# A change to a kernel

A Trainium2 kernel in raw Bass. Each change is traced through the code before it is run; then its result is given, and at the end why.

## The kernel

This version passes the check below. Parts that the changes do not touch are left out, as marked.

~~~python
from contextlib import ExitStack
import concourse.bass as bass
from concourse import mybir
F32 = mybir.dt.float32
F32R = mybir.dt.float32r
ACT = mybir.ActivationFunctionType
ALU = mybir.AluOpType
AX_X = mybir.AxisListType.X
P = 128
EPS = 1e-6
GB = 4
TOK = GB * P
WARM_UP = 10
STAGE = 2
BLK = 32
def column_map(KD, KH):
    at, out = 0, {}
    for name, n in (("n1", KD), ("f1b", 2 * KD), ("bq", KD), ("bk", KD), ("bv", KD),
                    ("n2", KD), ("f2b", 2 * KD), ("b1", KH)):
        out[name] = (at, at + n)
        at += n
    return out
def split3(hi_a, lo_a, hi_b, lo_b):
    return ((hi_a, hi_b), (hi_a, lo_b), (lo_a, hi_b))
def wait_used(engine, sem, uses):
    if not isinstance(uses, int) or uses > 0:
        engine.wait_ge(sem, uses)
def group_pairs(engine, pairs, body):
    for p in range(2):
        body(p, p, 0)
    with engine.Fori(1, pairs - 1) as i:
        for p in range(2):
            body(2 * i + p, p, i)
    for p in range(2):
        body(2 * (pairs - 1) + p, p, pairs - 1)
def cond_block_kernel(nc, x, xT, cols, rows, condT, wqT, wkT, wq, wk, wvT, wp, f1w, f2w, w1, w2, out, x2):
    B, N, D = x.shape
    H = w1.shape[1]
    KD, KH = D // P, H // P
    GROUPS = B // GB
    PAIRS = GROUPS // 2
    SCALE = float(D) ** -0.5
    assert P // BLK == KD and N == P and KD == GB and D == TOK and KH % 4 == 0
    cmap = column_map(KD, KH)
    with ExitStack() as ctx:
        def tensor(stack, name, shape, dt=F32):
            return stack.enter_context(nc.sbuf_tensor(name, shape, dt))
        def sem(name):
            return ctx.enter_context(nc.semaphore(name))
        def sems(name, n):
            return [sem(f"{name}{i}") for i in range(n)]
        def keep(name, shape, dt=F32):
            return tensor(ctx, name, shape, dt)
        vecs = keep("vecs", [P, cols.shape[1]])
        ident = keep("ident", [P, P])
# ... lines 56 to 62 left out
        coef = keep("coef", [P, 2 * KD, GB])
        h_hi = [keep(f"h_hi{p}", [P, KD, TOK], F32R) for p in range(2)]
        h_lo = [keep(f"h_lo{p}", [P, KD, TOK], F32R) for p in range(2)]
        with ExitStack() as early:
            xT_in = tensor(early, "xT_in", [P, KD, TOK])
        with ExitStack() as early:
            x_norm = [tensor(early, f"x_norm{r}", [P, D]) for r in range(2)]
            h_mlp = [tensor(early, f"h_mlp{r}", [P, KD, P]) for r in range(2)]
        x_row = keep("x_row", [P, D])
        blocks = keep("blocks", [P, D // BLK, 2, BLK])
        h_half = keep("h_half", [P, P // BLK, KD, 2, BLK])
        stage = [keep(f"stage{r}", [P, D]) for r in range(STAGE)]
        with ExitStack() as early:
            wqT_sb, wkT_sb, wvT_sb, wp_sb = (tensor(early, n, [P, KD, D]) for n in ("wqT", "wkT", "wvT", "wp"))
            f1w_sb, f2w_sb = (tensor(early, n, [P, KD, 2 * D]) for n in ("f1w", "f2w"))
        with ExitStack() as early:
            wqT_lo, wkT_lo, wvT_lo, wp_lo = (tensor(early, n, [P, KD, D], F32R)
                                             for n in ("wqT_lo", "wkT_lo", "wvT_lo", "wp_lo"))
        w1_hi, w1_lo = keep("w1_hi", [P, KD, H], F32R), keep("w1_lo", [P, KD, H], F32R)
        with ExitStack() as attn:
            def own(name, shape, dt=F32):
                return tensor(attn, name, shape, dt)
            qk_hi, qk_lo, vp_hi, vp_lo = (own(n, [P, KD, D], F32R) for n in ("qk_hi", "qk_lo", "vp_hi", "vp_lo"))
            film1 = own("film1", [P, 2 * KD, B])
            attn_bias = own("attn_bias", [P, D])
            wk_bq, wq_bk, bq_bk_terms = (own(n, [P, KD]) for n in ("wk_bq", "wq_bk", "bq_bk_terms"))
            bq_bk = own("bq_bk", [P, 1])
            h = own("h", [P, KD, TOK])
            key_bias = own("key_bias", [P, TOK])
            v_hi, v_lo = own("v_hi", [P, GB, D], F32R), own("v_lo", [P, GB, D], F32R)
            probs = own("probs", [P, GB, P])
            top, exp_bias, den, rden = (own(n, [P, GB]) for n in ("top", "exp_bias", "den", "rden"))
            pT_hi, pT_lo = own("pT_hi", [P, TOK], F32R), own("pT_lo", [P, TOK], F32R)
            with ExitStack() as early:
                condT_sb = tensor(early, "condT", [P, KD, B])
                row_hi, row_lo = (tensor(early, n, [P, D], F32R) for n in ("row_hi", "row_lo"))
                bp_wide = tensor(early, "bp_wide", [P, D])
                one_plus = tensor(early, "one_plus", [P, 2, KD])
            g = own("g", [P, KD, TOK])
        w2_hi, w2_lo = keep("w2_hi", [P, KH, D], F32R), keep("w2_lo", [P, KH, D], F32R)
        act_full = [keep(f"act_full{r}", [P, TOK]) for r in range(2)]
        act_hi = [keep(f"act_hi{r}", [P, TOK], F32R) for r in range(2)]
        act_lo = [keep(f"act_lo{r}", [P, TOK], F32R) for r in range(2)]
        def bank(name, shape):
            return ctx.enter_context(nc.psum_tensor(name, shape, F32))
        ring = [bank(f"ring{r}", [P, D]) for r in range(4)]
        turn = [bank(f"turn{r}", [P, KD, P]) for r in range(2)]
        score = bank("score", [P, GB, P])
        pT = bank("pT", [P, TOK])
        vec = score[:].rearrange("p b t -> p (b t)")
        film_ps = pT[:].rearrange("p (j b) -> p j b", j=2 * KD)
        hidden = [vec, pT[:]]
        loads = ("vecs", "condT", "f1w_shift", "f2w", "bp", "b2", "bq_row", "bk_row")
        loaded = {n: sem("loaded_" + n) for n in loads}
        qk_loaded = sems("qk_loaded", KD)
        f1w_loaded = sems("f1w_loaded", KD)
        wq_loaded, wk_loaded = sem("wq_loaded"), sem("wk_loaded")
        ident_zero, ident_done, const_done, warmed = (
            sem(n) for n in ("ident_zero", "ident_done", "const_done", "warmed"))
        row_added, row_hi_done, row_lo_done = (sem(n) for n in ("row_added", "row_hi_done", "row_lo_done"))
        prod_full, prod_hi, prod_lo = (sems(n, KD) for n in ("prod_full", "prod_hi", "prod_lo"))
        vec_done, row_full, row_read = (sem(n) for n in ("vec_done", "row_full", "row_read"))
        film_full, film_read, one_plus_done, bq_bk_done = (
            sem(n) for n in ("film_full", "film_read", "one_plus_done", "bq_bk_done"))
        wv_loaded = sems("wv_loaded", KD)
        weights_hi, weights_lo = sem("weights_hi"), sem("weights_lo")
        ones_r_done = sem("ones_r_done")
        xT_loaded, rstd_hi_done, rstd_lo_done, diag_done, spread, x_scaled, h_done = (
            sem(n) for n in ("xT_loaded", "rstd_hi_done", "rstd_lo_done", "diag_done", "spread", "x_scaled", "h_done"))
        h_last_done = sem("h_last_done")
        x_loaded, stored = ([sems(f"{n}{p}_", GB) for p in range(2)] for n in ("x_loaded", "stored"))
        summed, eps_added, rstd_done, normed, biased = (
            sem(n) for n in ("summed", "eps_added", "rstd_done", "normed", "biased"))
        turn_full, modulated = sems("turn_full", 2), sems("modulated", 2)
        transposed, moved = sem("transposed"), sem("moved")
        coef_ready, h_hi_done, h_lo_done = sem("coef_ready"), sem("h_hi_done"), sem("h_lo_done")
        ring_full, ring_read = sems("ring_full", 4), sems("ring_read", 4)
        key_bias_done, v_hi_done, scored, top_done, bias_done, exp_done = (
            sem(n) for n in ("key_bias_done", "v_hi_done", "scored", "top_done", "bias_done", "exp_done"))
        pT_full, pT_hi_done, pT_read, rden_done = (sem(n) for n in ("pT_full", "pT_hi_done", "pT_read", "rden_done"))
        piece_loaded, piece_hi, pieces_split = sems("piece_loaded", STAGE), sem("piece_hi"), sem("pieces_split")
        hidden_full, hidden_read = sems("hidden_full", 2), sems("hidden_read", 2)
        act_hi_done, act_lo_done, act_used = sems("act_hi_done", 2), sems("act_lo_done", 2), sems("act_used", 2)
        total_full, total_read = sems("total_full", GB), sems("total_read", GB)
        xT_chunks = xT.rearrange("(k p) n -> p k n", p=P)
        x_groups, x2_groups, out_groups = (a.rearrange("(g b) t d -> g t b d", b=GB) for a in (x, x2, out))
        def col(name):
            a, b = cmap[name]
            return vecs[:, a:b]
        def tokens(b):
            return slice(b * P, (b + 1) * P)
        wqT_hi, wkT_hi, wvT_hi, wp_hi = h_hi[1], h_lo[1], v_hi, v_lo
        wq_sb, wk_sb, bk_row, bq_row = wqT_sb, wkT_sb, stage[0], stage[1]
        row_terms = key_bias
        diag_hi, diag_lo = pT_hi, pT_lo
        square = turn[1][:].rearrange("p k t -> p (k t)")
        def before_mlp(n):
            return isinstance(n, int) and n == GROUPS - 1
        def piece(w_1, w_2, t):
            if t < KH:
                return w_1[:, :, t * P:(t + 1) * P]
            return w_2[:, t - KH, :].rearrange("p (a n) -> p a n", a=KD)
        def pool_low(n):
            return () if w1_pieces(n) else range(KD // 2)
        def stage_of(t):
            return stage[t % STAGE][:].rearrange("p (a n) -> p a n", a=KD)
        W1_AT = {n: range(c * KH // 4, (c + 1) * KH // 4) for c, n in enumerate((0, 1, GROUPS - 2, GROUPS - 1))}
        def w1_pieces(n):
            return W1_AT.get(n, ()) if isinstance(n, int) else ()
        SUM_AT, NORM_AT, FILM_AT, SPLIT_AT = 3, (4, 9), (8, 13), (9, 14)
        MOVES = (P // BLK) ** 2
        def h_mlp_of(n, b):
            if isinstance(n, int) and n == 0:
                return h_mlp[b % 2][:].rearrange("p k (t s) -> p k t s", s=BLK)
            return h_half[:, :, :, b % 2, :].rearrange("p t k s -> p k t s")
        def h_part(part, b):
            return part[:, :, tokens(b)].rearrange("p k (t s) -> p k t s", s=BLK)
        block = ctx.enter_context(nc.Block())
        @block.sync
        def _(sp):
            def chunked(a):
                return a.rearrange("(k p) n -> p k n", p=P)
            def load(m, use_source, p, b):
                sp.dma_start(x_in[p][:, b, :], use_source[m][:, b, :]).then_inc(x_loaded[p][b], 16)
            def load_xT(n):
                sp.dma_start(xT_in[:], xT_chunks[:, :, bass.ds(TOK * n, TOK)]).then_inc(xT_loaded, 16)
            def load_piece(t):
                if t >= STAGE:
                    sp.wait_ge(pieces_split, t - STAGE + 1)
                if t < KH:
                    src = w1[:, t * P:(t + 1) * P].rearrange("(k p) n -> p k n", p=P)
                else:
                    src = w2[(t - KH) * P:(t - KH + 1) * P, :].rearrange("p (a n) -> p a n", a=KD)
                sp.dma_start(stage_of(t), src).then_inc(piece_loaded[t % STAGE], 16)
            sp.dma_start(condT_sb[:], chunked(condT)).then_inc(loaded["condT"], 16)
            for j in range(KD):
                sp.dma_start(f1w_sb[:, :, tokens(j)], chunked(f1w)[:, :, tokens(j)]).then_inc(f1w_loaded[j], 16)
            for k in range(KD):
                sp.dma_start(wqT_sb[:, k, :], wqT[tokens(k), :]).then_inc(qk_loaded[k], 16)
                sp.dma_start(wkT_sb[:, k, :], wkT[tokens(k), :]).then_inc(qk_loaded[k], 16)
            sp.dma_start(vecs[:], cols).then_inc(loaded["vecs"], 16)
            sp.dma_start(f1w_sb[:, :, D:2 * D], chunked(f1w)[:, :, D:2 * D]).then_inc(loaded["f1w_shift"], 16)
            for k in range(KD):
                sp.dma_start(wvT_sb[:, k, :], wvT[tokens(k), :]).then_inc(wv_loaded[k], 16)
                sp.dma_start(wp_sb[:, k, :], wp[tokens(k), :]).then_inc(wv_loaded[k], 16)
            for b in range(GB):
                load(0, x_groups, 0, b)
# ... lines 210 to 219 left out
            def attention(n, p, i):
                if not before_mlp(n):
                    sp.wait_ge(h_hi_done, GB * n + GB)
                    load_xT(n + 1)
                for t in w1_pieces(n):
                    load_piece(t)
                if isinstance(i, int) and n == GROUPS - 1:
                    for t in range(KH, KH + STAGE):
                        load_piece(t)
                for b in range(GB):
                    sp.wait_ge(ring_read[b], 3 * n + 3)
                    sp.dma_start(x2_groups[n][:, b, :], x_in[p][:, b, :]).then_inc(stored[p][b], 16)
                if isinstance(i, int) and n == GROUPS - 1:
                    for t in range(KH + STAGE, KH + 2 * STAGE):
                        load_piece(t)
                for b in range(GB):
                    sp.wait_ge(stored[p][b], 16 * i + 16)
                    if isinstance(i, int) and i == PAIRS - 1:
                        load(p, x2_groups, p, b)
                    else:
                        load(n + 2, x_groups, p, b)
            def move_half(n, half):
                sp.wait_ge(transposed, GB * n - GB + 2 * half + 2)
                for a in range(P // BLK):
                    for t in range(P // BLK):
                        sp.dma_start(h_half[a * BLK:(a + 1) * BLK, t],
                                     blocks[t * BLK:(t + 1) * BLK, a * KD:(a + 1) * KD]).then_inc(moved, 16)
# ... lines 247 to 272 left out
        def _(pool):
# ... lines 274 to 280 left out
            pool.wait_ge(const_done, 3)
            nc.gpsimd.tensor_copy(ones_r[:], probs[:, 0, :]).then_inc(ones_r_done, 1)
            pool.wait_ge(ident_done, 1)
            pool.wait_ge(ones_r_done, 1)
            def norm(m):
                pool.wait_ge(summed, GB * m + GB)
                nc.gpsimd.tensor_tensor(rstd[:], sumsq[:], eps_sum[:].broadcast_to([P, GB]),
                                        ALU.add).then_inc(eps_added, 1)
                pool.wait_ge(eps_added, m + 1)
                nc.gpsimd.tensor_tensor(rstd[:], rstd[:], minus_half[:].broadcast_to([P, GB]),
                                        ALU.pow).then_inc(rstd_done, 1)
            def diagonals(m):
# ... lines 293 to 296 left out
                nc.gpsimd.tensor_tensor(rstd_lo[:], rstd[:], rstd_hi[:].bitcast(F32),
                                        ALU.subtract).then_inc(rstd_lo_done, 1)
                for part, diag in ((rstd_hi, diag_hi), (rstd_lo, diag_lo)):
                    if part is rstd_lo:
# ... lines 301 to 304 left out
            def add_bias(p, row):
                for b in range(GB):
                    last = nc.gpsimd.tensor_tensor(x_in[p][:, b, :], x_in[p][:, b, :], row[:], ALU.add)
                last.then_inc(biased, 1)
            def split_piece(t):
                pool.wait_ge(piece_loaded[t % STAGE], 16 * (t // STAGE) + 16)
                nc.gpsimd.tensor_copy(piece(w1_hi, w2_hi, t), stage_of(t)).then_inc(piece_hi, 1)
                pool.wait_ge(piece_hi, t + 1)
                nc.gpsimd.tensor_tensor(piece(w1_lo, w2_lo, t), stage_of(t), piece(w1_hi, w2_hi, t).bitcast(F32),
                                        ALU.subtract).then_inc(pieces_split, 1)
            def h_low(m, p, k):
                pool.wait_ge(h_hi_done, KD * m + k + 1)
                nc.gpsimd.tensor_tensor(h_lo[p][:, k, :], h[:, k, :], h_hi[p][:, k, :].bitcast(F32),
                                        ALU.subtract).then_inc(h_lo_done, 1)
            def attention(n, p, i):
                norm(n + 1)
                if not before_mlp(n):
                    diagonals(n + 1)
                for t in w1_pieces(n):
                    split_piece(t)
                if before_mlp(n):
                    pool.wait_ge(normed, GB)
                add_bias(1 - p, b2_wide if before_mlp(n) else attn_bias)
                if not before_mlp(n):
                    for k in pool_low(n):
                        h_low(n + 1, 1 - p, k)
            def mlp(n, p, i):
                late = []
                if isinstance(n, int) and n == 0:
                    for b in range(GB):
                        pool.wait_ge(ring_read[b], 3 * GROUPS)
                    for t in range(KH, KH + KH // 2):
                        split_piece(t)
# ... lines 338 to 354 left out
        def _(pe):
            def product(bank_ap, steps, full):
                for t, (a, b) in enumerate(steps):
                    mm = pe.matmul(bank_ap, a, b, start=t == 0, stop=t == len(steps) - 1)
                if full is not None:
                    mm.then_inc(full, 1)
            def spread_rstd(m):
                pe.wait_ge(diag_done, 2 * m + 2)
                wait_used(pe, x_scaled, KD * m)
                rows_ps = turn[0][:].rearrange("p k t -> p (k t)")
                pe.matmul(rows_ps, ones_r[:], diag_hi[:], start=True, stop=False)
                pe.matmul(rows_ps, ones_r[:], diag_lo[:], start=False, stop=True).then_inc(spread, 1)
            def transpose_x(b):
                r = b % 2
                pe.wait_ge(normed, b + 1)
                wait_used(pe, modulated[r], b // 2)
                for k in range(KD):
                    mm = pe.transpose(turn[r][:, k, :], x_norm[r][:, k * P:(k + 1) * P], ident[:])
                mm.then_inc(turn_full[r], 1)
            def film_product(w, j):
                product(film_ps[:, j, :], [(w[:, k, tokens(j)], condT_sb[:, k, :]) for k in range(KD)],
                        film_full if j == 2 * KD - 1 else None)
            def setup():
                def weight_product(w, k, a_hi, a_lo, b_hi, b_lo):
                    pe.wait_ge(weights_hi, 2 * (KD * w + k) + 2)
                    pe.wait_ge(weights_lo, 2 * (KD * w + k) + 2)
                    for c in range(KD):
                        if w == 1 and k == 0:
                            pe.wait_ge(prod_lo[c], 1)
                        for t, (a, b) in enumerate(split3(a_hi[:, k, tokens(c)], a_lo[:, k, tokens(c)],
                                                          b_hi[:, k, :], b_lo[:, k, :])):
                            mm = pe.matmul(ring[c][:], a, b, start=k == 0 and t == 0, stop=k == KD - 1 and t == 2)
                        if k == KD - 1:
                            mm.then_inc(prod_full[c], 1)
# ... lines 389 to 396 left out
                for k in range(KD):
                    weight_product(0, k, wqT_hi, wqT_lo, wkT_hi, wkT_lo)
                pe.wait_ge(loaded["f1w_shift"], 16)
                for j in range(KD, 2 * KD):
                    film_product(f1w_sb, j)
                for k in range(KD):
                    if k == KD - 1:
                        pe.wait_ge(ones_r_done, 1)
                        spread_rstd(0)
                    weight_product(1, k, wvT_hi, wvT_lo, wp_hi, wp_lo)
                pe.wait_ge(row_hi_done, 1)
                pe.wait_ge(row_lo_done, 1)
                product(vec, [(ones_r[:], row_hi[:]), (ones_r[:], row_lo[:])], row_full)
                pe.wait_ge(loaded["f2w"], 16)
                pe.wait_ge(film_read, 2 * KD)
                for j in range(2 * KD):
                    film_product(f2w_sb, j)
            def g_product(n, p):
                pe.wait_ge(h_hi_done, GB * n + GB)
                if isinstance(n, int) and n == 0:
                    for c in range(KD):
                        pe.wait_ge(prod_lo[c], 1)
                for j in range(KD):
                    if isinstance(n, int) and n == 0:
                        pe.wait_ge(prod_lo[j], 2)
                    wait_used(pe, ring_read[j], 3 * n)
                    for k in range(KD):
                        pe.matmul(ring[j][:], qk_hi[:, k, tokens(j)], h_hi[p][:, k, :], start=k == 0, stop=False)
                        pe.matmul(ring[j][:], qk_lo[:, k, tokens(j)], h_hi[p][:, k, :], start=False, stop=False)
                    pe.wait_ge(h_lo_done, GB * n + GB)
                    for k in range(KD):
                        mm = pe.matmul(ring[j][:], qk_hi[:, k, tokens(j)], h_lo[p][:, k, :],
                                       start=False, stop=k == KD - 1)
                    mm.then_inc(ring_full[j], 1)
            def v_product(n, p, b):
                pe.wait_ge(ring_read[b], 3 * n + 1)
                product(ring[b][:], [t for k in range(KD) for t in split3(
                    h_hi[p][:, k, tokens(b)], h_lo[p][:, k, tokens(b)], vp_hi[:, k, :], vp_lo[:, k, :])], ring_full[b])
            def scores(n):
                for j in range(KD):
                    pe.wait_ge(ring_read[j], 3 * n + 1)
                pe.wait_ge(key_bias_done, KD * n + KD)
                if isinstance(n, int) and n == 0:
                    pe.wait_ge(row_read, 1)
                    pe.wait_ge(ones_r_done, 1)
                wait_used(pe, exp_done, GB * n)
                for b in range(GB):
                    product(score[:, b, :],
                            [(g[:, k, tokens(b)], h[:, k, tokens(b)]) for k in range(KD)]
                            + [(key_bias[:, tokens(b)], ones_r[:].bitcast(F32))], scored if b == GB - 1 else None)
            def transpose_probs(n):
                pe.wait_ge(exp_done, GB * n + GB)
                if isinstance(n, int) and n == 0:
                    pe.wait_ge(film_read, 4 * KD)
                wait_used(pe, pT_read, n)
                for b in range(GB):
                    mm = pe.transpose(pT[:, tokens(b)], probs[:, b, :], ident[:])
                mm.then_inc(pT_full, 1)
            def output(n, b):
                pe.wait_ge(pT_read, n + 1)
                pe.wait_ge(ring_read[b], 3 * n + 2)
                product(ring[b][:], split3(pT_hi[:, tokens(b)], pT_lo[:, tokens(b)], v_hi[:, b, :], v_lo[:, b, :]),
                        ring_full[b])
            def attention(n, p, i):
                g_product(n, p)
                v_product(n, p, 0)
                scores(n)
                if not before_mlp(n):
                    spread_rstd(n + 1)
                v_product(n, p, 1)
                if before_mlp(n):
                    pe.wait_ge(x_scaled, KD * GROUPS)
                    transpose_x(0)
                    transpose_x(1)
                v_product(n, p, 2)
                if before_mlp(n):
                    transpose_x(2)
                    transpose_x(3)
                transpose_probs(n)
                v_product(n, p, 3)
                for b in range(GB):
                    output(n, b)
            def up(n, p, j):
                if j == 0:
                    pe.wait_ge(h_hi_done, GB * (GROUPS + n) + GB)
                    pe.wait_ge(h_lo_done, GB * (GROUPS + n) + GB)
                    if isinstance(n, int) and n == 0:
                        pe.wait_ge(exp_done, GB * GROUPS)
                        pe.wait_ge(pT_read, GROUPS)
                        pe.wait_ge(pieces_split, KH)
                wait_used(pe, hidden_read[j % 2], KH // 2 * n + j // 2)
                product(hidden[j % 2], [t for k in range(KD) for t in split3(
                    w1_hi[:, k, tokens(j)], w1_lo[:, k, tokens(j)], h_hi[p][:, k, :], h_lo[p][:, k, :])],
                    hidden_full[j % 2])
            def down(n, j):
# ... lines 492 to 495 left out
                if isinstance(n, int) and n == GROUPS - 1 and j == KH - 1:
                    pe.wait_ge(act_lo_done[r], use + 1)
                    for b in range(GB):
                        for t, (a, w) in enumerate(split3(act_hi[r][:, tokens(b)], act_lo[r][:, tokens(b)],
                                                          w2_hi[:, j, :], w2_lo[:, j, :])):
                            mm = pe.matmul(ring[b][:], a, w, start=False, stop=t == 2)
                        mm.then_inc(total_full[b], 1)
                    return
                for b in range(GB):
                    if j == 0:
                        wait_used(pe, total_read[b], n)
                    pe.matmul(ring[b][:], act_hi[r][:, tokens(b)], w2_hi[:, j, :], start=j == 0, stop=False)
                    pe.matmul(ring[b][:], act_hi[r][:, tokens(b)], w2_lo[:, j, :], start=False, stop=False)
                pe.wait_ge(act_lo_done[r], use + 1)
                for b in range(GB):
                    mm = pe.matmul(ring[b][:], act_lo[r][:, tokens(b)], w2_hi[:, j, :],
                                   start=False, stop=j == KH - 1)
                    if j == KH - 1:
# ... lines 514 to 516 left out
            def mlp(n, p, i):
                last = isinstance(n, int) and n == GROUPS - 1
                up(n, p, 0)
                for j in range(KH):
                    if j + 1 < KH:
                        up(n, p, j + 1)
                    down(n, j)
# ... lines 524 to 527 left out
        def _(act):
            def sum_squares(m, p, use, b):
                act.wait_ge(x_loaded[p][b], 16 * use + 16)
                if b == 0:
                    wait_used(act, rstd_done, m)
                wait_used(act, summed, GB * m + b)
                nc.scalar.activation(square, x_in[p][:, b, :], ACT.Square,
                                     accum_out=sumsq[:, b:b + 1]).then_inc(summed, 1)
            def modulate_last(m):
                k = KD - 1
                act.wait_ge(x_scaled, KD * m + k + 1)
                act.wait_ge(coef_ready, m + 1)
                for b in range(GB):
                    last = nc.scalar.activation(h[:, k, tokens(b)], xT_in[:, k, tokens(b)], ACT.Identity,
                                                bias=coef[:, KD + k, b:b + 1], scale=coef[:, k, b:b + 1])
                last.then_inc(h_last_done, 1)
            def h_high(m, p, k):
                if k < KD - 1:
                    act.wait_ge(h_done, (KD - 1) * m + k + 1)
                else:
                    act.wait_ge(h_last_done, m + 1)
                nc.scalar.copy(h_hi[p][:, k, :], h[:, k, :]).then_inc(h_hi_done, 1)
            def h_high_mlp(n, p, b):
                act.wait_ge(modulated[b % 2], 2 * n + b // 2 + 1)
                nc.scalar.copy(h_part(h_hi[p], b), h_mlp_of(n, b)).then_inc(h_hi_done, 1)
            def modulate(n, b):
                act.wait_ge(coef_ready, GROUPS + n + 1)
                if isinstance(n, int) and n == 0:
                    act.wait_ge(turn_full[1], b // 2 + 1)
                    act.wait_ge(h_lo_done, GB * GROUPS + b - 1)
                    source = turn[1][:].rearrange("p k (t s) -> p k t s", s=BLK)
                else:
                    act.wait_ge(moved, 16 * MOVES * (2 * n - 2 + b // 2 + 1))
                    source = h_mlp_of(n, b)
                for k in range(KD):
                    last = nc.scalar.activation(h_mlp_of(n, b)[:, k], source[:, k], ACT.Identity,
                                                bias=coef[:, KD + k, b:b + 1], scale=coef[:, k, b:b + 1])
                last.then_inc(modulated[1], 1)
            def high_part(w, hi, c):
                act.wait_ge(prod_full[c], w + 1)
                nc.scalar.copy(hi[:, c, :], ring[c][:]).then_inc(prod_hi[c], 1)
            def v_high(n, b):
                act.wait_ge(ring_full[b], 3 * n + 2)
                nc.scalar.copy(v_hi[:, b, :], ring[b][:]).then_inc(v_hi_done, 1)
            def attention(n, p, i):
                for j in range(KD):
                    act.wait_ge(ring_full[j], 3 * n + 1)
                    nc.scalar.activation(g[:, j, :], ring[j][:], ACT.Identity,
                                         bias=wk_bq[:, j:j + 1]).then_inc(ring_read[j], 1)
                    if j >= 1:
                        sum_squares(n + 1, 1 - p, i + p, j - 1)
                sum_squares(n + 1, 1 - p, i + p, GB - 1)
                v_high(n, 0)
                act.wait_ge(bias_done, n + 1)
                for b in range(GB):
                    nc.scalar.activation(probs[:, b, :], score[:, b, :], ACT.Exp, bias=exp_bias[:, b:b + 1],
                                         scale=SCALE, accum_out=den[:, b:b + 1]).then_inc(exp_done, 1)
                v_high(n, 1)
                if before_mlp(n):
                    modulate(0, 1)
                    h_high_mlp(0, 1 - p, 0)
                    h_high_mlp(0, 1 - p, 1)
                    v_high(n, 2)
                    modulate(0, 3)
                else:
                    modulate_last(n + 1)
                    h_high(n + 1, 1 - p, 0)
                    h_high(n + 1, 1 - p, 1)
                    v_high(n, 2)
                act.wait_ge(pT_full, n + 1)
                nc.scalar.copy(pT_hi[:], pT[:]).then_inc(pT_hi_done, 1)
                if before_mlp(n):
                    h_high_mlp(0, 1 - p, 2)
                    v_high(n, 3)
                    h_high_mlp(0, 1 - p, 3)
                else:
                    h_high(n + 1, 1 - p, 2)
                    v_high(n, 3)
                    h_high(n + 1, 1 - p, 3)
            def gelu(n, j):
                r, use = j % 2, KH // 2 * n + j // 2
                act.wait_ge(hidden_full[r], use + 1)
                if r == 0:
                    wait_used(act, act_used[0], use)
                elif j == 1:
                    wait_used(act, total_full[GB - 1], n)
                else:
                    act.wait_ge(act_used[1], (KH // 2 - 1) * n + j // 2)
                b1 = col("b1")[:, j:j + 1]
                nc.scalar.activation(act_hi[r][:], hidden[r], ACT.Gelu, bias=b1).then_inc(act_hi_done[r], 1)
                nc.scalar.activation(act_full[r][:], hidden[r], ACT.Gelu, bias=b1).then_inc(hidden_read[r], 1)
            def mlp(n, p, i):
                last = isinstance(n, int) and n == GROUPS - 1
                if isinstance(n, int) and n == 0:
                    for b in range(GB):
                        act.wait_ge(ring_read[b], 3 * GROUPS)
                for j in range(KH):
                    gelu(n, j)
                    if not last and j == SUM_AT:
                        for b in range(GB):
                            sum_squares(GROUPS + n + 1, 1 - p, PAIRS + i + p, b)
                    if not last and j in FILM_AT:
                        modulate(n + 1, 2 * FILM_AT.index(j) + 1)
                    if not last and j in SPLIT_AT:
                        for b in range(2):
                            h_high_mlp(n + 1, 1 - p, 2 * SPLIT_AT.index(j) + b)
            for w, part_loaded, pairs in ((0, qk_loaded, ((wqT_hi, wqT_sb), (wkT_hi, wkT_sb))),
                                          (1, wv_loaded, ((wvT_hi, wvT_sb), (wp_hi, wp_sb)))):
                for k in range(KD):
                    act.wait_ge(part_loaded[k], 32)
                    for hi, src in pairs:
                        nc.scalar.copy(hi[:, k, :], src[:, k, :]).then_inc(weights_hi, 1)
            for c in range(KD):
                high_part(0, qk_hi, c)
            act.wait_ge(warmed, 1)
            for b in range(GB):
                sum_squares(0, 0, 0, b)
            act.wait_ge(row_added, KD)
            nc.scalar.copy(row_hi[:], row_terms[:]).then_inc(row_hi_done, 1)
            modulate_last(0)
            for k in range(KD):
                h_high(0, 0, k)
            for c in range(KD):
                high_part(1, vp_hi, c)
# ... lines 652 to 657 left out
        def _(dve):
            def scale_x(m, k):
                if k == 0:
                    dve.wait_ge(xT_loaded, 16 * m + 16)
                    dve.wait_ge(spread, m + 1)
                dve.scalar_tensor_tensor(xT_in[:, k, :], xT_in[:, k, :], float(D) ** 0.5,
                                         turn[0][:].rearrange("p k t -> p (k t)"), ALU.mult,
                                         ALU.mult).then_inc(x_scaled, 1)
            def modulate_attn(m, k):
                dve.wait_ge(x_scaled, KD * m + k + 1)
                for b in range(GB):
                    last = dve.tensor_scalar(h[:, k, tokens(b)], xT_in[:, k, tokens(b)], coef[:, k, b:b + 1],
                                             coef[:, KD + k, b:b + 1], ALU.mult, ALU.add)
                last.then_inc(h_done, 1)
            def h_low_attn(m, p, k):
                dve.wait_ge(h_hi_done, KD * m + k + 1)
                dve.tensor_tensor(h_lo[p][:, k, :], h[:, k, :], h_hi[p][:, k, :].bitcast(F32),
                                  ALU.subtract).then_inc(h_lo_done, 1)
            def normalize(p, b):
                dve.wait_ge(rstd_done, GROUPS + 1)
                wait_used(dve, turn_full[b % 2], b // 2)
                dve.tensor_scalar(x_norm[b % 2][:].rearrange("p (k a s) -> p a k s", k=KD, s=BLK),
                                  x_in[p][:, b, :].rearrange("p (a k s) -> p a k s", k=KD, s=BLK),
                                  rstd[:, b:b + 1], float(D) ** 0.5, ALU.mult, ALU.mult).then_inc(normed, 1)
            def normalize_and_turn(n, p, b):
                dve.wait_ge(rstd_done, GROUPS + n + 1)
                wait_used(dve, transposed, GB * n - GB + b)
                dve.tensor_scalar(x_row[:], x_in[p][:, b, :], rstd[:, b:b + 1], float(D) ** 0.5,
                                  ALU.mult, ALU.mult).then_inc(normed, 1)
                dve.wait_ge(normed, GB * n + b + 1)
                wait_used(dve, moved, 16 * MOVES * (2 * n - 2 + b // 2))
                if b % 2 == 0:
                    dve.wait_ge(h_lo_done, GB * (GROUPS + n) + b)
                dve.transpose(blocks[:, :, b % 2, :],
                              x_row[:].rearrange("p (c s) -> p c s", s=BLK)).then_inc(transposed, 1)
            def take_coef(m, film, group):
                dve.tensor_copy(coef[:], film[:, :, bass.ds(GB * group, GB)]).then_inc(coef_ready, 1)
                dve.wait_ge(coef_ready, m + 1)
            def modulate(n, b):
                if isinstance(n, int) and n == 0:
                    dve.wait_ge(turn_full[0], b // 2 + 1)
                    dve.wait_ge(h_lo_done, GB * GROUPS + b - 1)
                    source = turn[0][:].rearrange("p k (t s) -> p k t s", s=BLK)
                else:
                    dve.wait_ge(moved, 16 * MOVES * (2 * n - 2 + b // 2 + 1))
                    source = h_mlp_of(n, b)
                for k in range(KD):
                    last = dve.tensor_scalar(h_mlp_of(n, b)[:, k], source[:, k], coef[:, k, b:b + 1],
                                             coef[:, KD + k, b:b + 1], ALU.mult, ALU.add)
                last.then_inc(modulated[0], 1)
            def h_low(n, p, b):
                dve.wait_ge(h_hi_done, GB * (GROUPS + n) + b + 1)
                dve.tensor_tensor(h_part(h_lo[p], b), h_mlp_of(n, b), h_part(h_hi[p][:].bitcast(F32), b),
                                  ALU.subtract).then_inc(h_lo_done, 1)
            def low_part(w, hi, lo, c):
                dve.wait_ge(prod_hi[c], w + 1)
                dve.tensor_tensor(lo[:, c, :], ring[c][:], hi[:, c, :].bitcast(F32),
                                  ALU.subtract).then_inc(prod_lo[c], 1)
            def film_coefs(f, film, bias, norm_w):
                dve.wait_ge(film_full, f + 1)
                for k in range(KD):
                    dve.tensor_scalar(film[:, k, :], film_ps[:, k, :], one_plus[:, f, k:k + 1],
                                      col(norm_w)[:, k:k + 1], ALU.add, ALU.mult).then_inc(film_read, 1)
                    dve.tensor_scalar(film[:, KD + k, :], film_ps[:, KD + k, :], col(bias)[:, KD + k:KD + k + 1],
                                      None, ALU.add).then_inc(film_read, 1)
            def weights_low(w, k, a_sb, a_hi, a_lo, b_sb, b_hi, b_lo):
                dve.wait_ge(weights_hi, 2 * (KD * w + k) + 2)
                for src, hi, lo in ((a_sb, a_hi, a_lo), (b_sb, b_hi, b_lo)):
                    dve.tensor_tensor(lo[:, k, :], src[:, k, :], hi[:, k, :].bitcast(F32),
                                      ALU.subtract).then_inc(weights_lo, 1)
            def add_row_terms(k):
                dve.wait_ge(wv_loaded[k], 32)
                if k == 0:
                    dve.tensor_scalar(row_terms[:], wp_sb[:, k, :], col("bv")[:, k:k + 1], None,
                                      ALU.mult).then_inc(row_added, 1)
                else:
                    dve.wait_ge(row_added, k)
                    dve.scalar_tensor_tensor(row_terms[:], wp_sb[:, k, :], col("bv")[:, k:k + 1], row_terms[:],
                                             ALU.mult, ALU.add).then_inc(row_added, 1)
            def row_sums(w_sb, row, into):
                for c in range(KD):
                    dve.tensor_tensor_reduce(w_sb[:, c, :], w_sb[:, c, :], row[:], 1.0, 0.0, ALU.mult, ALU.add,
                                             into[:, c:c + 1]).then_inc(vec_done, 1)
            def setup():
                for k in range(KD):
                    weights_low(0, k, wqT_sb, wqT_hi, wqT_lo, wkT_sb, wkT_hi, wkT_lo)
                dve.wait_ge(loaded["vecs"], 16)
                dve.tensor_tensor_reduce(bq_bk_terms[:], col("bq"), col("bk"), 1.0, 0.0, ALU.mult, ALU.add,
# ... lines 746 to 748 left out
                for k in range(KD):
# ... lines 750 to 752 left out
                    add_row_terms(k)
                    weights_low(1, k, wvT_sb, wvT_hi, wvT_lo, wp_sb, wp_hi, wp_lo)
                dve.wait_ge(one_plus_done, 2)
                film_coefs(0, film1, "f1b", "n1")
                dve.wait_ge(film_read, 2 * KD)
                take_coef(0, film1, 0)
                dve.wait_ge(row_hi_done, 1)
                dve.tensor_tensor(row_lo[:], row_terms[:], row_hi[:].bitcast(F32), ALU.subtract).then_inc(row_lo_done, 1)
                for k in range(KD):
                    scale_x(0, k)
# ... lines 763 to 775 left out
                dve.wait_ge(wq_loaded, 16)
                row_sums(wq_sb, bk_row, wq_bk)
                film_coefs(1, film2, "f2b", "n2")
                dve.wait_ge(vec_done, 2 * KD)
                dve.wait_ge(bq_bk_done, 1)
                key_terms(0)
            def key_terms(m):
                dve.wait_ge(h_done, (KD - 1) * m + KD - 1)
                dve.wait_ge(h_last_done, m + 1)
                dve.tensor_scalar(key_bias[:], h[:, 0, :], wq_bk[:, 0:1], bq_bk[:], ALU.mult,
                                  ALU.add).then_inc(key_bias_done, 1)
                for k in range(1, KD):
                    dve.wait_ge(key_bias_done, KD * m + k)
                    dve.scalar_tensor_tensor(key_bias[:], h[:, k, :], wq_bk[:, k:k + 1], key_bias[:],
                                             ALU.mult, ALU.add).then_inc(key_bias_done, 1)
            def v_low(n, b):
                dve.wait_ge(v_hi_done, GB * n + b + 1)
                dve.tensor_tensor(v_lo[:, b, :], ring[b][:], v_hi[:, b, :].bitcast(F32),
                                  ALU.subtract).then_inc(ring_read[b], 1)
            def attention(n, p, i):
                q = 1 - p
                to_mlp = before_mlp(n)
                if to_mlp:
                    normalize(q, 0)
                    normalize(q, 1)
                v_low(n, 0)
                dve.wait_ge(scored, n + 1)
                dve.tensor_reduce(top[:], score[:], AX_X, ALU.max).then_inc(top_done, 1)
                dve.wait_ge(top_done, n + 1)
                dve.tensor_scalar(exp_bias[:], top[:], -SCALE, None, ALU.mult).then_inc(bias_done, 1)
                if to_mlp:
                    take_coef(GROUPS, film2, 0)
                else:
                    take_coef(n + 1, film1, n + 1)
                if to_mlp:
                    normalize(q, 2)
                    modulate(0, 0)
                    normalize(q, 3)
                    v_low(n, 1)
                    h_low(0, q, 0)
                else:
                    for k in range(KD):
                        scale_x(n + 1, k)
                    for k in range(KD - 1):
                        modulate_attn(n + 1, k)
                if to_mlp:
                    dve.wait_ge(exp_done, GB * n + GB)
                    dve.reciprocal(rden[:], den[:]).then_inc(rden_done, 1)
                    h_low(0, q, 1)
                    modulate(0, 2)
                dve.wait_ge(pT_hi_done, n + 1)
                dve.tensor_tensor(pT_lo[:], pT[:], pT_hi[:].bitcast(F32), ALU.subtract).then_inc(pT_read, 1)
                if not to_mlp:
                    v_low(n, 1)
                    dve.wait_ge(exp_done, GB * n + GB)
                    dve.reciprocal(rden[:], den[:]).then_inc(rden_done, 1)
                v_low(n, 2)
                if to_mlp:
                    h_low(0, q, 2)
                else:
                    if not pool_low(n):
                        h_low_attn(n + 1, q, 0)
                v_low(n, 3)
                dve.wait_ge(rden_done, n + 1)
                dve.wait_ge(biased, n + 1)
                for b in range(GB):
                    if b == 1:
                        if to_mlp:
                            h_low(0, q, 3)
                        else:
                            for k in range(1, KD):
                                if k not in pool_low(n):
                                    h_low_attn(n + 1, q, k)
                    dve.wait_ge(ring_full[b], 3 * n + 3)
                    dve.scalar_tensor_tensor(x_in[p][:, b, :], ring[b][:], rden[:, b:b + 1], x_in[p][:, b, :],
                                             ALU.mult, ALU.add).then_inc(ring_read[b], 1)
                if not to_mlp:
                    key_terms(n + 1)
            def mlp(n, p, i):
                q = 1 - p
                last = isinstance(n, int) and n == GROUPS - 1
                for j in range(KH):
                    r, use = j % 2, KH // 2 * n + j // 2
                    dve.wait_ge(hidden_read[r], use + 1)
                    dve.tensor_tensor(act_lo[r][:], act_full[r][:], act_hi[r][:].bitcast(F32),
                                      ALU.subtract).then_inc(act_lo_done[r], 1)
                    if last:
                        continue
# ... lines 864 to 874 left out
                for b in range(GB):
                    dve.wait_ge(total_full[b], n + 1)
                    dve.tensor_tensor(x_in[p][:, b, :], ring[b][:], x_in[p][:, b, :], ALU.add).then_inc(total_read[b], 1)
            setup()
            group_pairs(dve, PAIRS, attention)
            group_pairs(dve, PAIRS, mlp)
def kernel(**inputs):
    import numpy as np
    import concourse.bacc as bacc
    from concourse.bass_utils import run_bass_kernel_spmd
    def get(name):
        return np.asarray(inputs["L0_cond_" + name])
    def columns(v):
        return v.reshape(-1, P).T
    def by_blocks(a):
        n = P // BLK
        return a.reshape(*a.shape[:-1], -1, n, n, BLK).swapaxes(-3, -2).reshape(a.shape)
# ... lines 892 to 906 left out
    args = [nc.dram_tensor(k, v.shape, mybir.dt.from_np(v.dtype), kind="ExternalInput").ap()
            for k, v in arrays.items()]
    shape = arrays["x_dram"].shape
    out = nc.dram_tensor("out_dram", shape, F32, kind="ExternalOutput").ap()
    x2 = nc.dram_tensor("x2_scratch", shape, F32, kind="Internal").ap()
# ... lines 912 to 915 left out
~~~

## The check

Each version is built for the chip and then run in the instruction-level simulator with its race detector on. The run must end, and the outputs must be finite and agree with the reference within bounds. A version can fail by a data race, a semaphore race, a deadlock, NaN or inf, wrong values, a read of memory that it has not written, or a refusal by the build. The simulator fills memory that was never written with NaN and refuses most reads of bytes that still belong to an earlier tile.

## Change 1, to the kernel above

~~~diff
--- before.py
+++ after.py
@@ -89,16 +89,20 @@
             bq_bk = own("bq_bk", [P, 1])
             h = own("h", [P, KD, TOK])
             key_bias = own("key_bias", [P, TOK])
-            v_hi, v_lo = own("v_hi", [P, GB, D], F32R), own("v_lo", [P, GB, D], F32R)
+            with ExitStack() as early:
+                wvT_hi, wp_hi = (tensor(early, n, [P, KD, D], F32R) for n in ("wvT_hi", "wp_hi"))
+            v, g = own("v", [P, GB, D]), own("g", [P, KD, TOK])
             probs = own("probs", [P, GB, P])
             top, exp_bias, den, rden = (own(n, [P, GB]) for n in ("top", "exp_bias", "den", "rden"))
-            pT_hi, pT_lo = own("pT_hi", [P, TOK], F32R), own("pT_lo", [P, TOK], F32R)
+            with ExitStack() as early:
+                row_lo = tensor(early, "row_lo", [P, D], F32R)
+            pT_sb = own("pT_sb", [P, TOK])
+            diag_hi, diag_lo = own("diag_hi", [P, TOK], F32R), own("diag_lo", [P, TOK], F32R)
             with ExitStack() as early:
                 condT_sb = tensor(early, "condT", [P, KD, B])
-                row_hi, row_lo = (tensor(early, n, [P, D], F32R) for n in ("row_hi", "row_lo"))
+                row_hi = tensor(early, "row_hi", [P, D], F32R)
                 bp_wide = tensor(early, "bp_wide", [P, D])
                 one_plus = tensor(early, "one_plus", [P, 2, KD])
-            g = own("g", [P, KD, TOK])
         w2_hi, w2_lo = keep("w2_hi", [P, KH, D], F32R), keep("w2_lo", [P, KH, D], F32R)
         act_full = [keep(f"act_full{r}", [P, TOK]) for r in range(2)]
         act_hi = [keep(f"act_hi{r}", [P, TOK], F32R) for r in range(2)]
@@ -137,9 +141,9 @@
         transposed, moved = sem("transposed"), sem("moved")
         coef_ready, h_hi_done, h_lo_done = sem("coef_ready"), sem("h_hi_done"), sem("h_lo_done")
         ring_full, ring_read = sems("ring_full", 4), sems("ring_read", 4)
-        key_bias_done, v_hi_done, scored, top_done, bias_done, exp_done = (
-            sem(n) for n in ("key_bias_done", "v_hi_done", "scored", "top_done", "bias_done", "exp_done"))
-        pT_full, pT_hi_done, pT_read, rden_done = (sem(n) for n in ("pT_full", "pT_hi_done", "pT_read", "rden_done"))
+        key_bias_done, scored, top_done, bias_done, exp_done = (
+            sem(n) for n in ("key_bias_done", "scored", "top_done", "bias_done", "exp_done"))
+        pT_full, pT_read, rden_done = (sem(n) for n in ("pT_full", "pT_read", "rden_done"))
         piece_loaded, piece_hi, pieces_split = sems("piece_loaded", STAGE), sem("piece_hi"), sem("pieces_split")
         hidden_full, hidden_read = sems("hidden_full", 2), sems("hidden_read", 2)
         act_hi_done, act_lo_done, act_used = sems("act_hi_done", 2), sems("act_lo_done", 2), sems("act_used", 2)
@@ -151,10 +155,9 @@
             return vecs[:, a:b]
         def tokens(b):
             return slice(b * P, (b + 1) * P)
-        wqT_hi, wkT_hi, wvT_hi, wp_hi = h_hi[1], h_lo[1], v_hi, v_lo
+        wqT_hi, wkT_hi = h_hi[1], h_lo[1]
         wq_sb, wk_sb, bk_row, bq_row = wqT_sb, wkT_sb, stage[0], stage[1]
         row_terms = key_bias
-        diag_hi, diag_lo = pT_hi, pT_lo
         square = turn[1][:].rearrange("p k t -> p (k t)")
         def before_mlp(n):
             return isinstance(n, int) and n == GROUPS - 1
@@ -455,8 +458,7 @@
             def output(n, b):
                 pe.wait_ge(pT_read, n + 1)
                 pe.wait_ge(ring_read[b], 3 * n + 2)
-                product(ring[b][:], split3(pT_hi[:, tokens(b)], pT_lo[:, tokens(b)], v_hi[:, b, :], v_lo[:, b, :]),
-                        ring_full[b])
+                product(ring[b][:], [(pT_sb[:, tokens(b)], v[:, b, :])], ring_full[b])
             def attention(n, p, i):
                 g_product(n, p)
                 v_product(n, p, 0)
@@ -566,9 +568,9 @@
             def high_part(w, hi, c):
                 act.wait_ge(prod_full[c], w + 1)
                 nc.scalar.copy(hi[:, c, :], ring[c][:]).then_inc(prod_hi[c], 1)
-            def v_high(n, b):
+            def keep_v(n, b):
                 act.wait_ge(ring_full[b], 3 * n + 2)
-                nc.scalar.copy(v_hi[:, b, :], ring[b][:]).then_inc(v_hi_done, 1)
+                nc.scalar.copy(v[:, b, :], ring[b][:]).then_inc(ring_read[b], 1)
             def attention(n, p, i):
                 for j in range(KD):
                     act.wait_ge(ring_full[j], 3 * n + 1)
@@ -577,32 +579,32 @@
                     if j >= 1:
                         sum_squares(n + 1, 1 - p, i + p, j - 1)
                 sum_squares(n + 1, 1 - p, i + p, GB - 1)
-                v_high(n, 0)
+                keep_v(n, 0)
                 act.wait_ge(bias_done, n + 1)
                 for b in range(GB):
                     nc.scalar.activation(probs[:, b, :], score[:, b, :], ACT.Exp, bias=exp_bias[:, b:b + 1],
                                          scale=SCALE, accum_out=den[:, b:b + 1]).then_inc(exp_done, 1)
-                v_high(n, 1)
+                keep_v(n, 1)
                 if before_mlp(n):
                     modulate(0, 1)
                     h_high_mlp(0, 1 - p, 0)
                     h_high_mlp(0, 1 - p, 1)
-                    v_high(n, 2)
+                    keep_v(n, 2)
                     modulate(0, 3)
                 else:
                     modulate_last(n + 1)
                     h_high(n + 1, 1 - p, 0)
                     h_high(n + 1, 1 - p, 1)
-                    v_high(n, 2)
+                    keep_v(n, 2)
                 act.wait_ge(pT_full, n + 1)
-                nc.scalar.copy(pT_hi[:], pT[:]).then_inc(pT_hi_done, 1)
+                nc.scalar.copy(pT_sb[:], pT[:]).then_inc(pT_read, 1)
                 if before_mlp(n):
                     h_high_mlp(0, 1 - p, 2)
-                    v_high(n, 3)
+                    keep_v(n, 3)
                     h_high_mlp(0, 1 - p, 3)
                 else:
                     h_high(n + 1, 1 - p, 2)
-                    v_high(n, 3)
+                    keep_v(n, 3)
                     h_high(n + 1, 1 - p, 3)
             def gelu(n, j):
                 r, use = j % 2, KH // 2 * n + j // 2
@@ -788,17 +790,12 @@
                     dve.wait_ge(key_bias_done, KD * m + k)
                     dve.scalar_tensor_tensor(key_bias[:], h[:, k, :], wq_bk[:, k:k + 1], key_bias[:],
                                              ALU.mult, ALU.add).then_inc(key_bias_done, 1)
-            def v_low(n, b):
-                dve.wait_ge(v_hi_done, GB * n + b + 1)
-                dve.tensor_tensor(v_lo[:, b, :], ring[b][:], v_hi[:, b, :].bitcast(F32),
-                                  ALU.subtract).then_inc(ring_read[b], 1)
             def attention(n, p, i):
                 q = 1 - p
                 to_mlp = before_mlp(n)
                 if to_mlp:
                     normalize(q, 0)
                     normalize(q, 1)
-                v_low(n, 0)
                 dve.wait_ge(scored, n + 1)
                 dve.tensor_reduce(top[:], score[:], AX_X, ALU.max).then_inc(top_done, 1)
                 dve.wait_ge(top_done, n + 1)
@@ -811,7 +808,6 @@
                     normalize(q, 2)
                     modulate(0, 0)
                     normalize(q, 3)
-                    v_low(n, 1)
                     h_low(0, q, 0)
                 else:
                     for k in range(KD):
@@ -823,19 +819,14 @@
                     dve.reciprocal(rden[:], den[:]).then_inc(rden_done, 1)
                     h_low(0, q, 1)
                     modulate(0, 2)
-                dve.wait_ge(pT_hi_done, n + 1)
-                dve.tensor_tensor(pT_lo[:], pT[:], pT_hi[:].bitcast(F32), ALU.subtract).then_inc(pT_read, 1)
                 if not to_mlp:
-                    v_low(n, 1)
                     dve.wait_ge(exp_done, GB * n + GB)
                     dve.reciprocal(rden[:], den[:]).then_inc(rden_done, 1)
-                v_low(n, 2)
                 if to_mlp:
                     h_low(0, q, 2)
                 else:
                     if not pool_low(n):
                         h_low_attn(n + 1, q, 0)
-                v_low(n, 3)
                 dve.wait_ge(rden_done, n + 1)
                 dve.wait_ge(biased, n + 1)
                 for b in range(GB):
~~~

### Trace

1. The diff, hunk by hunk.
- Allocations: `v_hi`, `v_lo`, `pT_hi`, `pT_lo` go. `wvT_hi` and `wp_hi` become an early pair, with `v` and `g` placed after it. `row_lo` is early, with `pT_sb` after it. `diag_hi` and `diag_lo` are their own. `condT`, `row_hi`, `bp_wide`, `one_plus` come last.
- Semaphores: `v_hi_done` and `pT_hi_done` go.
- Aliases: `wvT_hi`, `wp_hi`, `diag_*` are no longer aliases.
- PE `output`: one F32 product of `pT_sb` and `v` into `ring[b]`.
- ACT: `keep_v` copies `ring[b]` to `v` and increments `ring_read[b]`; the `pT` copy increments `pT_read`.
- DVE: every `v_low`, the `pT_lo` subtraction and their waits go.

2. Sizes. `film_ps` splits 512 columns by j = 8, and `film_product` writes a B-wide slice, so B = 64, GROUPS = 16, PAIRS = 8. KH is not printed; `SPLIT_AT` reaches 14 and KH is a multiple of 4, so 16 is assumed for offsets. From the start of `attn`, ignoring padding: four weight products to 32768, `film1` to 34816, `attn_bias` to 36864, small vectors to 36916, `h` to 45108, `key_bias` to 47156. Then `v` (over `wvT_hi`) to 55348, `g` (over `wp_hi`) to 63540, `probs` to 65588, four small ones to 65652, `pT_sb` (over `row_lo`) to 67700, diagonals to 71796, early group to about 76950. The old end was about 77940, so the block does not grow.

3. Is `wvT_hi` or `wp_hi` overwritten while still read? ACT writes them in its setup loop. Readers are DVE `weights_low(1, ...)` and PE `weight_product(1, ...)`, which waits for `weights_hi` and `weights_lo`. The first `g` write waits `act.wait_ge(ring_full[j], 1)`, incremented in `g_product(0)`, later in PE's queue. The Trainium skill's TensorE page says matmuls start and complete in program order, so those reads are over. `keep_v(0, 0)` waits for `ring_full[0]` at 2, later still. No overlap in time.

4. `row_lo` under `pT_sb`: DVE writes it, PE reads it in the `vec` product after `row_lo_done`. ACT writes `pT_sb` only after `pT_full` 1, later on PE. `condT`, `row_hi`, `bp_wide`, `one_plus` formerly ended under `g`; now nothing in `attn` is allocated over them. The setup reads of `condT_sb` by `film_product(f2w_sb, j)` are safe.

5. Who writes `v` and `pT_sb` before `output` reads them? `output(n, b)` waits `pT_read` n+1 and `ring_read[b]` 3n+2. For n = 0: the `g` activation makes `ring_read[b]` 1, `keep_v(0, b)` makes it 2 after writing `v[:, b, :]`, and the DVE final makes it 3. For n = 7: 22, 23, 24. For n = 15: 46, 47, 48. Both reads follow their own writer's completion.

6. Can an increment of `ring_read` come from the wrong writer? The next group's `g` increment needs `ring_full[j]` at 3n+4, from `g_product(n+1)`, which waits `ring_read[j]` 3n+3. The `keep_v` increment needs `v_product`, which waits 3n+1. The DVE final needs `ring_full[b]` 3n+3, from `output`, which waits 3n+2. Each increment follows the one before, so a wait has one meaning.

7. Reuse across groups. `keep_v(n, b)` overwrites `v[:, b, :]` read by `output(n-1, b)`; its `ring_full[b]` 3n+2 comes from a later PE matmul. The `pT_sb` copy waits for `pT_full` n+1, also behind those outputs. `transpose_probs(n)` waits for `pT_read` n, so the PSUM `pT` bank is not rewritten under ACT. DVE no longer reads `pT` there, leaving one reader. The question of a bank conflict is settled.

8. Diagonals, partly left out. Writing `diag_*` for n+1 follows `summed` 4(n+1)+4. ACT raises that only after `ring_full[j]` 3n+1, from `g_product(n)`, which PE issues after `spread_rstd(n)` read the old diagonals. The separate buffers also end the sharing with the probability copy.

9. Which orders did the removed DVE waits supply? `scale_x(n+1)`, `modulate_attn` and `take_coef` remain behind `dve.wait_ge(scored, n + 1)`. Old `coef` readers: `scores(n)` waits for the full `key_bias_done`, whose `key_terms(n)` waited for `h_last_done`, so ACT's `modulate_last(n)` is finished. Old `h` readers in `h_low` are finished because `g_product(n)` waits `h_lo_done` 4n+4. `rden` keeps its `exp_done` and `rden_done` waits. The final add waits for `ring_full[b]` 3n+3 and `biased`. These orders survive without `v_low`.

10. A cycle in a middle group, n = 7? ACT's `keep_v(7, 0)` needs `v_product(7, 0)`, which needs only a `g` increment. The exponentials need DVE's bias. PE then does `spread_rstd(8)`: it needs `x_scaled` 32, reached by `scale_x(7)` in the previous group, and `diag_done` 18 from Pool, fed by `sum_squares` already issued. `keep_v(7, 2)` follows `h_high` 0 and 1, which need DVE work behind `scored`. `pT_full` needs only `exp_done` and the older `pT_read`. `keep_v(7, 3)` follows `h_high` 2; DVE waits for `h_hi` 3 only after final 0, and PE's `output(7, 3)` needs no DVE step of that kind. It moves.

11. The last group, n = 15. DVE does `normalize` 0 and 1; PE transposes them after `v_product` 1, which no longer needs DVE at all. `normalize(2)` waits `turn_full[0]` 1; `h_low(0, q, 0)` waits `h_hi_done` 65, which ACT reaches after `keep_v` 1, `modulate(0, 1)` and `modulated[0]` 1. ACT's `modulate(0, 3)` waits `h_lo_done` 66 from `h_low` 1, which needs `h_hi_done` 66, already issued. PE's third transpose needs `modulated[0]` 1, its fourth `modulated[1]` 1. `h_low` 2 waits for ACT's `h_high_mlp` 2 after the `pT_sb` copy, and no PE instruction before that copy waits for it. Every chain ends at an earlier instruction.

12. The MLP overlay: `w2_lo` spans to 65536 and `act_full[0]` to 67584, over `pT_sb`; later activation buffers cover the diagonals and early group. ACT waits `ring_read[b]` 48 for all b before `gelu`, and Pool waits the same before `split_piece(KH)`. Those increments follow the last outputs, hence the last reads of `v`, `pT_sb`, `rden`. DVE's `act_lo` writes follow `hidden_read`. `up(0)` still waits `pT_read` 16 before reusing the `pT` bank.

13. Operands: `output` multiplies F32 by F32, as `scores` does, here 128 rows by 512 columns, into one 2 KiB bank with start and stop set. ACT reads PSUM and writes F32 to SBUF, which the Trainium skill's PSUM page permits. Unsplit F32 replaces a three-term approximation of the same product, so values should hold.

14. Weighing: no printed path yields a fault. The riskiest access is ACT's `pT_sb` copy over bytes of the previous output's operand and setup's `row_lo`; `act.wait_ge(pT_full, n + 1)` closes it. Left-out lines of `diagonals`, `setup` and `down` remain the residual doubt. The forecast is a pass.

Verdict before the run: it passes the check (chance of passing: 90 in 100).

### Result

The version passed the check. It also gave the right result on a Trainium2 chip.

## Why change 1 passed

A near version read memory that it had not written, or went out of bounds:

~~~text
RuntimeError: Attempt to read data for sbuf tensor wp_hi (id: 59) accessed memory that's potentially conflicting with
  - diag_hi (line 47, 
~~~

From that version to this one:

~~~diff
--- before.py
+++ after.py
@@ -92,15 +92,16 @@
             with ExitStack() as early:
                 wvT_hi, wp_hi = (tensor(early, n, [P, KD, D], F32R) for n in ("wvT_hi", "wp_hi"))
-            v = own("v", [P, GB, D])
+            v, g = own("v", [P, GB, D]), own("g", [P, KD, TOK])
             probs = own("probs", [P, GB, P])
             top, exp_bias, den, rden = (own(n, [P, GB]) for n in ("top", "exp_bias", "den", "rden"))
+            with ExitStack() as early:
+                row_lo = tensor(early, "row_lo", [P, D], F32R)
             pT_sb = own("pT_sb", [P, TOK])
             diag_hi, diag_lo = own("diag_hi", [P, TOK], F32R), own("diag_lo", [P, TOK], F32R)
             with ExitStack() as early:
                 condT_sb = tensor(early, "condT", [P, KD, B])
-                row_hi, row_lo = (tensor(early, n, [P, D], F32R) for n in ("row_hi", "row_lo"))
+                row_hi = tensor(early, "row_hi", [P, D], F32R)
                 bp_wide = tensor(early, "bp_wide", [P, D])
                 one_plus = tensor(early, "one_plus", [P, 2, KD])
-            g = own("g", [P, KD, TOK])
         w2_hi, w2_lo = keep("w2_hi", [P, KH, D], F32R), keep("w2_lo", [P, KH, D], F32R)
         act_full = [keep(f"act_full{r}", [P, TOK]) for r in range(2)]
@@ -635,6 +636,4 @@
             for w, part_loaded, pairs in ((0, qk_loaded, ((wqT_hi, wqT_sb), (wkT_hi, wkT_sb))),
                                           (1, wv_loaded, ((wvT_hi, wvT_sb), (wp_hi, wp_sb)))):
-                if w == 1:
-                    act.wait_ge(ones_r_done, 1)
                 for k in range(KD):
                     act.wait_ge(part_loaded[k], 32)
~~~

The most fragile place is the storage under `wp_hi`. ACT fills it in setup, and PE reads it through the last `weight_product(1, k, wvT_hi, wvT_lo, wp_hi, wp_lo)`. In that loop, at `k == KD - 1`, PE first calls `spread_rstd(0)`, whose `pe.wait_ge(diag_done, 2 * m + 2)` needs both diagonals already written. So Pool's diagonals for group 0 must land before the final read of `wp_hi`.

In the near version only `v` (8192 bytes a partition) followed the early pair and covered `wvT_hi`. Counted unpadded from the start of `wp_hi`, `probs` and the small tensors end at 2112, `pT_sb` at 4160, `diag_hi` at 6208 and `diag_lo` at 8256, against 8192 bytes of `wp_hi`. The message names `wp_hi` and `diag_hi`; the reader is likely PE or DVE `weights_low`, since the message is cut.

The line `v, g = own("v", [P, GB, D]), own("g", [P, KD, TOK])` puts `g` there instead. Its first write waits `act.wait_ge(ring_full[j], 3 * n + 1)`, after those PE reads in program order. The diagonals and `probs` now lie beyond `wp_hi`, so the removed `act.wait_ge(ones_r_done, 1)` has no overlap of `probs` with `wp_hi` left to guard. The rule, from code and message: bytes of an early tensor may be written through a buffer laid over it only after the last read of what they hold.

The trace in hindsight. The forecast was right. Steps 2 and 3 decided it: offsets put `g` alone over `wp_hi`, and its first write waits for `g_product(0)`. Step 8 took the diagonals only for later groups; the group 0 hazard closes through step 2's offsets, never spelled out.

Step 11's "which no longer needs DVE at all" is false: `v_product` waits `ring_read[b]` at 3n+1, an ACT increment in both versions, and its `h_lo` operand for n = 15 comes from DVE, since `pool_low(14)` is empty.

Step 2 assumed KH 16, which step 12's offsets use; step 8 rested partly on the left-out `diagonals`. The run settles the doubt about left-out lines for this check, and the chip run gave the right result.

To carry over. When early buffers lose an alias and get their own storage, check each tensor laid over them for its first write, setup writes included, against the last setup read of the early buffer.
